# Edge ranking phase: write the dst-ordered edge list directly and rank it only when dst turns out unsorted

A Trainium2 kernel in raw Bass, reviewed for correctness before it was run.

## The reference

~~~python
import numpy as np
import jax
import jax.numpy as jnp
def _softmax(x, axis=-1):
    return jax.nn.softmax(x, axis=axis)
def _gelu(x):
    return jax.nn.gelu(x, approximate=True)
def _silu(x):
    return jax.nn.silu(x)
def _sigmoid(x):
    return jax.nn.sigmoid(x)
def _layernorm(x, axis=-1, eps=1e-05):
    m = jnp.mean(x, axis=axis, keepdims=True)
    v = jnp.var(x, axis=axis, keepdims=True)
    return (x - m) / jnp.sqrt(v + eps)
def _scatter_add(tgt, idx, src, axis=0):
    return tgt.at[idx].add(src)
def _segment_sum(src, seg, n):
    return jax.ops.segment_sum(src, seg, n)
kernel_name = 'mk_gnn_preln_d2_gnn_r32_3d8029'
def setup_inputs(seed: int=0):
    np.random.seed(seed)
    _w = jnp.asarray
    def _rec_inputs():
        import jax
        import jax.numpy as jnp
        _gk = jax.random.key(seed)
        x = -0.0003713 + 1 * jax.random.normal(jax.random.fold_in(_gk, 1), (50000, 256), jnp.float32)
        src = jax.random.randint(jax.random.fold_in(_gk, 2), (25000,), 0, 50000, jnp.int32)
        dst = jnp.minimum((50000 * jax.random.uniform(jax.random.fold_in(_gk, 3), (25000,)) ** 2.0).astype(jnp.int32), 49999)
        _o = jnp.argsort(dst, stable=True)
        src = src[_o]
        dst = dst[_o]
        return (x, src, dst)
    x, src, dst = _rec_inputs()
    def _L0_gnn_setup():
        import jax, jax.numpy as jnp
        import numpy as np
        HEAD = 8
        D = 128
        GIN = 256
        GOUT = 256
        N = 50000
        E = 25000
        def gt_layer(edge_index, embeds, qT, kT, vT, ln_s, ln_b):
            rows, cols = (edge_index[0], edge_index[1])
            n, d = embeds.shape
            hd = d // HEAD
            rowE = embeds[rows]
            colE = embeds[cols]
            q = (rowE @ qT).reshape(-1, HEAD, hd)
            k = (colE @ kT).reshape(-1, HEAD, hd)
            v = (colE @ vT).reshape(-1, HEAD, hd)
            att = jnp.clip(jnp.einsum('ehd,ehd->eh', q, k), -10.0, 10.0)
            expAtt = jnp.exp(att)
            attNorm = jax.ops.segment_sum(expAtt, rows, num_segments=n)[rows]
            att = expAtt / (attNorm + 1e-08)
            res = (att[..., None] * v).reshape(-1, d)
            agg = jax.ops.segment_sum(res, rows, num_segments=n)
            out = agg + embeds
            mu = jnp.mean(out, axis=-1, keepdims=True)
            var = jnp.mean((out - mu) ** 2, axis=-1, keepdims=True)
            return (out - mu) / jnp.sqrt(var + 1e-06) * ln_s + ln_b
        key = jax.random.key(seed)
        ks = jax.random.split(key, 16)
        def xavier(k, shape):
            lim = np.sqrt(6.0 / (shape[0] + shape[1]))
            return jax.random.uniform(k, shape, jnp.float32, -lim, lim)
        inp = {'x': jax.random.normal(ks[0], (N, GIN), jnp.float32), 'edge_index': jax.random.randint(ks[1], (2, E), 0, N, jnp.int64), 'W_P_w': xavier(ks[2], (GIN, D)), 'W_P_b': jnp.zeros((D,), jnp.float32), 'W_pos': jax.random.uniform(ks[3], (1, D), jnp.float32, -0.02, 0.02), 'q1': xavier(ks[4], (D, D)), 'k1': xavier(ks[5], (D, D)), 'v1': xavier(ks[6], (D, D)), 'ln1_s': jnp.ones((D,), jnp.float32), 'ln1_b': jnp.zeros((D,), jnp.float32), 'q2': xavier(ks[7], (D, D)), 'k2': xavier(ks[8], (D, D)), 'v2': xavier(ks[9], (D, D)), 'ln2_s': jnp.ones((D,), jnp.float32), 'ln2_b': jnp.zeros((D,), jnp.float32), 'inv_w': xavier(ks[10], (D, GOUT)), 'inv_b': jnp.zeros((GOUT,), jnp.float32)}
        return inp
    _L0_gnn_all = _L0_gnn_setup()
    _L0_gnn_in = {k: v for k, v in _L0_gnn_all.items() if k in ('W_P_w', 'W_P_b', 'W_pos', 'q1', 'k1', 'v1', 'ln1_s', 'ln1_b', 'q2', 'k2', 'v2', 'ln2_s', 'ln2_b', 'inv_w', 'inv_b')}
    del _L0_gnn_all
    def _L1_gnn_setup():
        import jax, jax.numpy as jnp
        import numpy as np
        EPS = 1e-12
        def l2_normalize_rows(x):
            nrm = jnp.sqrt(jnp.sum(x * x, axis=1, keepdims=True))
            return x / jnp.maximum(nrm, EPS)
        key = jax.random.key(seed)
        k1, k2, k3, k4 = jax.random.split(key, 4)
        n, din, dout, E = (3125, 256, 256, 50000)
        x = jax.random.normal(k1, (n, din), dtype=jnp.float32)
        edge_index = jax.random.randint(k2, (2, E), 0, n, dtype=jnp.int64)
        s = float(np.sqrt(6.0 / (din + dout)))
        W_gcn = jax.random.uniform(k3, (din, dout), jnp.float32, -s, s)
        b_gcn = jnp.zeros((dout,), jnp.float32)
        W_V = jax.random.uniform(k4, (din, dout), jnp.float32, -s, s)
        return {'x': x, 'edge_index': edge_index, 'W_gcn': W_gcn, 'b_gcn': b_gcn, 'W_V': W_V}
    _L1_gnn_all = _L1_gnn_setup()
    _L1_gnn_in = {k: v for k, v in _L1_gnn_all.items() if k in ('W_gcn', 'b_gcn', 'W_V')}
    del _L1_gnn_all
    return {'x': x, 'src': src, 'dst': dst, 'L0_gnn_W_P_w': _L0_gnn_in['W_P_w'], 'L0_gnn_W_P_b': _L0_gnn_in['W_P_b'], 'L0_gnn_W_pos': _L0_gnn_in['W_pos'], 'L0_gnn_q1': _L0_gnn_in['q1'], 'L0_gnn_k1': _L0_gnn_in['k1'], 'L0_gnn_v1': _L0_gnn_in['v1'], 'L0_gnn_ln1_s': _L0_gnn_in['ln1_s'], 'L0_gnn_ln1_b': _L0_gnn_in['ln1_b'], 'L0_gnn_q2': _L0_gnn_in['q2'], 'L0_gnn_k2': _L0_gnn_in['k2'], 'L0_gnn_v2': _L0_gnn_in['v2'], 'L0_gnn_ln2_s': _L0_gnn_in['ln2_s'], 'L0_gnn_ln2_b': _L0_gnn_in['ln2_b'], 'L0_gnn_inv_w': _L0_gnn_in['inv_w'], 'L0_gnn_inv_b': _L0_gnn_in['inv_b'], 'L1_gnn_W_gcn': _L1_gnn_in['W_gcn'], 'L1_gnn_b_gcn': _L1_gnn_in['b_gcn'], 'L1_gnn_W_V': _L1_gnn_in['W_V']}
def reference(x, src, dst, L0_gnn_W_P_w, L0_gnn_W_P_b, L0_gnn_W_pos, L0_gnn_q1, L0_gnn_k1, L0_gnn_v1, L0_gnn_ln1_s, L0_gnn_ln1_b, L0_gnn_q2, L0_gnn_k2, L0_gnn_v2, L0_gnn_ln2_s, L0_gnn_ln2_b, L0_gnn_inv_w, L0_gnn_inv_b, L1_gnn_W_gcn, L1_gnn_b_gcn, L1_gnn_W_V):
    import jax
    import jax.numpy as jnp
    def _L0_gnn_ref(x, edge_index, W_P_w, W_P_b, W_pos, q1, k1, v1, ln1_s, ln1_b, q2, k2, v2, ln2_s, ln2_b, inv_w, inv_b):
        import jax, jax.numpy as jnp
        import numpy as np
        HEAD = 8
        D = 128
        GIN = 256
        GOUT = 256
        N = 50000
        E = 25000
        def gt_layer(edge_index, embeds, qT, kT, vT, ln_s, ln_b):
            rows, cols = (edge_index[0], edge_index[1])
            n, d = embeds.shape
            hd = d // HEAD
            rowE = embeds[rows]
            colE = embeds[cols]
            q = (rowE @ qT).reshape(-1, HEAD, hd)
            k = (colE @ kT).reshape(-1, HEAD, hd)
            v = (colE @ vT).reshape(-1, HEAD, hd)
            att = jnp.clip(jnp.einsum('ehd,ehd->eh', q, k), -10.0, 10.0)
            expAtt = jnp.exp(att)
            attNorm = jax.ops.segment_sum(expAtt, rows, num_segments=n)[rows]
            att = expAtt / (attNorm + 1e-08)
            res = (att[..., None] * v).reshape(-1, d)
            agg = jax.ops.segment_sum(res, rows, num_segments=n)
            out = agg + embeds
            mu = jnp.mean(out, axis=-1, keepdims=True)
            var = jnp.mean((out - mu) ** 2, axis=-1, keepdims=True)
            return (out - mu) / jnp.sqrt(var + 1e-06) * ln_s + ln_b
        z = x @ W_P_w + W_P_b
        embeds = z + W_pos
        embeds = gt_layer(edge_index, embeds, q1, k1, v1, ln1_s, ln1_b)
        embeds = gt_layer(edge_index, embeds, q2, k2, v2, ln2_s, ln2_b)
        return embeds @ inv_w + inv_b
    def _L1_gnn_ref(x, edge_index, W_gcn, b_gcn, W_V):
        import jax, jax.numpy as jnp
        import numpy as np
        EPS = 1e-12
        def l2_normalize_rows(x):
            nrm = jnp.sqrt(jnp.sum(x * x, axis=1, keepdims=True))
            return x / jnp.maximum(nrm, EPS)
        n = x.shape[0]
        beta = 0.1
        H = l2_normalize_rows(x)
        XW = H @ W_gcn
        loop = jnp.arange(n, dtype=edge_index.dtype)
        src = jnp.concatenate([edge_index[0], loop])
        dst = jnp.concatenate([edge_index[1], loop])
        deg = jax.ops.segment_sum(jnp.ones_like(dst, dtype=XW.dtype), dst, num_segments=n)
        dinv = jax.lax.rsqrt(jnp.maximum(deg, 1e-30))
        norm = dinv[src] * dinv[dst]
        msg = XW[src] * norm[:, None]
        z_local = jax.ops.segment_sum(msg, dst, num_segments=n) + b_gcn
        HtH = H.T @ H
        z_global = beta / n * (H @ HtH @ W_V)
        out = jax.nn.relu(z_local + z_global)
        return l2_normalize_rows(out)
    edge_index = jnp.stack([src, dst])
    h = jnp.maximum(_layernorm(x, axis=-1), 0.0)
    x = x + _L0_gnn_ref(h, edge_index, L0_gnn_W_P_w, L0_gnn_W_P_b, L0_gnn_W_pos, L0_gnn_q1, L0_gnn_k1, L0_gnn_v1, L0_gnn_ln1_s, L0_gnn_ln1_b, L0_gnn_q2, L0_gnn_k2, L0_gnn_v2, L0_gnn_ln2_s, L0_gnn_ln2_b, L0_gnn_inv_w, L0_gnn_inv_b)
    h = jnp.maximum(_layernorm(x, axis=-1), 0.0)
    x = x + _L1_gnn_ref(h, edge_index, L1_gnn_W_gcn, L1_gnn_b_gcn, L1_gnn_W_V)
    return x
_drawn_inputs = setup_inputs
def setup_inputs(seed=0):
    import zlib
    import numpy as np
    out = dict(_drawn_inputs(seed))
    spreads = {'L0_gnn_W_P_b': (0.0, 0.1),
     'L0_gnn_ln1_s': (1.0, 0.2),
     'L0_gnn_ln1_b': (0.0, 0.1),
     'L0_gnn_ln2_s': (1.0, 0.2),
     'L0_gnn_ln2_b': (0.0, 0.1),
     'L0_gnn_inv_b': (0.0, 0.1),
     'L1_gnn_b_gcn': (0.0, 0.1)}
    factors = {'L0_gnn_W_pos': 5.813, 'L1_gnn_W_V': 8.0}
    for name, (base, spread) in spreads.items():
        noise = np.random.default_rng([zlib.crc32(name.encode()), seed]).standard_normal(out[name].shape)
        drawn = base * np.exp(spread * noise) if base else spread * noise
        out[name] = jnp.asarray(drawn.astype(out[name].dtype))
    for name, factor in factors.items():
        out[name] = (out[name] * factor).astype(out[name].dtype)
    return out
~~~

## The kernel before

This version passed the check below.

Parts that the change does not touch are left out, as marked.

~~~python
from contextlib import ExitStack
import concourse.bass as bass
from concourse import mybir
ALU = mybir.AluOpType
ACT = mybir.ActivationFunctionType
AX_X = mybir.AxisListType.X
F32 = mybir.dt.float32
BF16 = mybir.dt.bfloat16
I32 = mybir.dt.int32
P = 128
QUAD = 96
N = 50000
E = 25000
W = 256
D = 128
HEADS = 8
HD = D // HEADS
NT = -(-E // P)
EP = NT * P
HT = NT // 2
ET = 4
EG = NT // ET
G = 3
NG = N // (G * P)
TAIL = N - NG * G * P
DIG = 256
KEYS = DIG * DIG
EW = D + 4
XW = W + 8
LIST = EP + P
SKIP = 100000.0
EPS_X = 1e-5
EPS_E = 1e-6
EPS_ATT = 1e-8
EPS_L2 = 1e-12
BETA = 0.1
assert TAIL <= P and NT % (2 * ET) == ET and N <= KEYS
def need(eng, sem, count):
    if isinstance(count, int) and count <= 0:
        return
    eng.wait_ge(sem, count)
def pace(eng, passed, sem, count):
    if isinstance(count, int) and count <= 0:
        return
    eng.wait_ge(sem, count)
    eng.sem_inc(passed, 1)
def dma_count(g, slot, slots, per=16):
    return (g - slot) * (per // slots) + per
def phase_sems(nc, ctx, suffix=""):
# ... lines 50 to 53 left out
    def sem(name):
        held.append(nc.alloc_semaphore(name + suffix))
        return held[-1]
    ctx.callback(close)
    return sem
def run_steps(eng, step, total, lo, hi, unroll):
    assert (hi - lo) % unroll == 0
    for s in range(lo):
# ... lines 62 to 67 left out
def program(nc, x, src, dst, W_P_w, W_P_b, W_pos, q1, k1, v1, ln1_s, ln1_b, q2, k2, v2, ln2_s,
            ln2_b, inv_w, inv_b, W_gcn, b_gcn, W_V, out):
    def dram(name, shape, dt=F32):
        return nc.dram_tensor(name, shape, dt, kind="Internal").ap()
# ... lines 72 to 78 left out
    with ExitStack() as ctx:
        def sb(name, shape, dt=F32):
            return ctx.enter_context(nc.sbuf_tensor(name, shape, dt))
# ... lines 82 to 89 left out
        for name in ("keyI", "otherI", "finI"):
            c[name] = sb(name, [P, 2, NT], I32)
        weights(nc, c, W_P_w, W_P_b, W_pos, q1, k1, v1, ln1_s, ln1_b, q2, k2, v2, ln2_s, ln2_b,
                inv_w, inv_b, W_gcn, b_gcn, W_V)
# ... lines 94 to 100 left out
def weights(nc, c, W_P_w, W_P_b, W_pos, q1, k1, v1, ln1_s, ln1_b, q2, k2, v2, ln2_s, ln2_b,
            inv_w, inv_b, W_gcn, b_gcn, W_V):
    with ExitStack() as ctx:
        def sb(name, shape, dt=F32):
            return ctx.enter_context(nc.sbuf_tensor(name, shape, dt))
# ... lines 106 to 111 left out
        ps_bias = ctx.enter_context(nc.psum_tensor("ps_bias", [P, W], F32))
        ps_mean = ctx.enter_context(nc.psum_tensor("ps_mean", [P, W], F32))
        loaded = sem("weights_loaded")
        ones_set = sem("ones_set")
        ident_set = sem("ident_set")
# ... lines 117 to 135 left out
        def _(sp):
            for o, i in loads:
                sp.dma_start(o, i).then_inc(loaded, 16)
        @block.gpsimd
        def _(pool):
            pool.memset(c["ones"][:, :], 1.0).then_inc(ones_set, 1)
            pool.memset(c["eps"][:, 0:1], EPS_X)
            pool.memset(c["eps"][:, 1:2], EPS_E)
            pool.wait_ge(ones_set, 1)
            pool.affine_select(out=c["ident"][:, :], in_=c["ones"][:, :], compare_op=ALU.is_equal, fill=0.0,
                               base=0, pattern=[[1, P]], channel_multiplier=-1)
            pool.affine_select(out=c["e127"][:, :], in_=c["ones"][:, 0:1], compare_op=ALU.is_equal, fill=0.0,
                               base=1 - P, pattern=[[0, 1]], channel_multiplier=1).then_inc(ident_set, 1)
        @block.vector
        def _(dve):
            dve.wait_ge(loaded, 16 * len(loads))
            dve.wait_ge(ones_set, 1)
            dve.tensor_scalar(ln2b_all[:, :], c["ones"][:, :], ln2b_col[:, :], None, ALU.mult).then_inc(col_spread, 1)
            dve.tensor_tensor(c["bias0"][:, :], c["bias0"][:, :], pos_b[:, :], ALU.add)
            dve.wait_ge(bias_mm, 1)
            dve.tensor_tensor(c["bias2"][:, :], ps_bias[:, :], invb[:, :], ALU.add)
            dve.tensor_scalar(c["w2"][:, :], c["w2"][:, :], ln2s_col[:, :], None, ALU.mult).then_inc(scaled, 1)
            dve.wait_ge(mean_mm, 1)
            dve.scalar_tensor_tensor(out=c["w2c"][:, :], in0=ps_mean[:, :], scalar=-1.0 / D, in1=c["w2"][:, :],
                                     op0=ALU.mult, op1=ALU.add)
        @block.tensor
        def _(pe):
            pe.wait_ge(col_spread, 1)
            pe.matmul(ps_bias[:, :], ln2b_all[:, :], c["w2"][:, :], start=True, stop=True).then_inc(bias_mm, 1)
            pe.wait_ge(scaled, 1)
            pe.matmul(ps_mean[:, :], c["ones"][:, :], c["w2"][:, :], start=True, stop=True).then_inc(mean_mm, 1)
def rank_edges(nc, c, t):
    with ExitStack() as ctx:
        def sb(name, shape, dt=F32):
            return ctx.enter_context(nc.sbuf_tensor(name, shape, dt))
        def ps(name, shape):
            return ctx.enter_context(nc.psum_tensor(name, shape, F32))
        sem = phase_sems(nc, ctx)
        keyT = sb("keyT", [HT, 2, 2, P], I32)
        digT = sb("digT", [HT, 2, 2, 2, P], I32)
        keyTF = sb("keyTF", [HT, 3, 2, 2, P])
        ke = sb("ke", [P, 3, 2, NT])
        iota = sb("iota_digit", [P, DIG], BF16)
# ... lines 179 to 187 left out
        start = sb("start", [P, 2, 2, DIG])
        seen = sb("seen", [P, 2, 2, DIG])
        krow = sb("krow", [P, 2, ET * P])
        hrow = sb("hrow", [P, 2, ET * P])
        ohT = sb("onehotT", [P, 2, 2, ET * P])
        dupj = sb("dup_junk", [P, ET, ET * P])
        selj = sb("sel_junk", [P, ET, DIG])
        dup = sb("dup", [P, 2, ET])
        sel = sb("sel", [P, ET])
        pairs = sb("pairs", [P, NT, 2], I32)
        idx = sb("scatter_idx", [P, 2, ET], I32)
        pay = sb("scatter_pairs", [P, 2, ET, 2], I32)
        npcol = sb("npcol", [P, 2])
        off = sb("digit_off", [P, 2, ET * P])
        pos = sb("pos", [P, 2 * NT])
        sentinel = sb("sentinel", [2, 2], I32)
        hist = [ps(f"hist{i}", [P, 512]) for i in range(4)]
        rows = ps("rows", [P, ET, DIG])
        runs = [ps(f"runs{i}", [P, 512]) for i in range(2)]
        def chosen(slot, j):
            return hist[j // 2][:, (j % 2) * DIG:(j % 2 + 1) * DIG] if slot else rows[:, j, :]
        padded = sem("keys_padded")
        loaded = sem("keys_loaded")
        digits = sem("digits")
        floats = sem("floats")
        rows_stored = sem("key_rows_stored")
        consts = sem("rank_consts")
        turned = sem("keys_turned")
# ... lines 216 to 225 left out
        start_ready = sem("start_ready")
        krow_loaded = [sem(f"krow_loaded{i}") for i in range(2)]
        sp_passed = sem("rank_sp_passed")
        ohT_ready = sem("onehotT_ready")
        dup_ready = sem("dup_ready")
        rows_ready = sem("rows_ready")
        sel_ready = sem("sel_ready")
        oh2_ready = sem("onehot2_ready")
        run_ready = sem("run_ready")
        seen_ready = sem("seen_ready")
        pos_ready = sem("pos_ready")
        pairs_ready = sem("pairs_ready")
        idx_ready = sem("scatter_idx_ready")
        pool_passed = sem("rank_pool_passed")
        npcol_ready = sem("npcol_ready")
        off_ready = sem("digit_off_ready")
        pair_stored = [sem(f"pair_stored{i}") for i in range(2)]
        block = ctx.enter_context(nc.Block())
        def rank_steps(eng, step, l):
            for b in range(l * EG, l * EG + 3):
                step(b, b, l)
            with eng.Fori(l * EG + 3, (l + 1) * EG - 1, 2) as i:
                for u in range(2):
                    step(i + u, l * EG + 3 + u, l)
        @block.sync
        def _(sp):
            sp.wait_ge(padded, 1)
            full = (NT - 1) * P
            for l, a in enumerate((t["src"], t["dst"])):
                sp.dma_start(keyT[:, l, 0, :], a[0:HT * P].rearrange("(r c) -> r c", c=P)).then_inc(loaded, 16)
                sp.dma_start(keyT[0:HT - 1, l, 1, :], a[HT * P:full].rearrange("(r c) -> r c", c=P)).then_inc(loaded, 16)
                sp.dma_start(keyT[HT - 1:HT, l, 1, 0:E - full], a[full:E].rearrange("(r c) -> r c", r=1)).then_inc(loaded, 16)
            sp.wait_ge(floats, 2)
            for kind in range(2):
                for l in range(2):
                    sp.dma_start(t["DIGROW"][kind, l].rearrange("(a r c) -> r a c", a=2, c=P),
                                 keyTF[:, kind, l, :, :]).then_inc(rows_stored, 16)
            for l in range(2):
                sp.dma_start(t["SORTED"][l * LIST + EP:l * LIST + EP + 2, :], sentinel[:, :]).then_inc(rows_stored, 16)
            sp.wait_ge(rows_stored, 96)
            def step(b, m, l):
                pace(sp, sp_passed, dup_ready, b - 1)
                pace(sp, sp_passed, ohT_ready, b - 1)
                off = (b - l * EG) * (ET * P)
                for tile, kind in ((krow, 0), (hrow, 1)):
                    sp.dma_start(tile[:, m % 2, :], t["DIGROW"][kind, l, bass.ds(off, ET * P)].partition_broadcast(P)
                                 ).then_inc(krow_loaded[m % 2], 16)
            step(0, 0, 0)
            step(1, 1, 0)
            for l in range(2):
                if l == 1:
                    step(EG, EG, 1)
                    step(EG + 1, EG + 1, 1)
                lo = l * EG + 2
                with sp.Fori(lo, (l + 1) * EG - 2, 2) as i:
                    for u in range(2):
                        step(i + u, lo + u, l)
                step((l + 1) * EG - 1, (l + 1) * EG - 1, l)
            sp.wait_ge(aux_ready, 2)
            for k in range(2):
                sp.dma_start(t["AUX"][k].rearrange("(h p l) -> p h l", h=2, l=DIG), aux[:, k, :, :]).then_inc(aux_stored, 16)
            sp.wait_ge(aux_stored, 32)
        @block.gpsimd
        def _(pool):
            pool.iota(iota[:, :], [[1, DIG]], base=0, channel_multiplier=0, allow_small_or_imprecise_dtypes=True)
            for h in range(2):
                pool.iota(pcol[:, h:h + 1], [[0, 1]], base=h * P, channel_multiplier=1,
                          allow_small_or_imprecise_dtypes=True)
            pool.memset(onesw[:, :], 1.0)
            pool.memset(earlier[:, 0:(ET - 1) * P], 1.0)
            pool.affine_select(out=below[:, :], in_=c["ones"][:, :], compare_op=ALU.is_gt, fill=0.0,
                               base=0, pattern=[[1, P]], channel_multiplier=-1)
            pool.affine_select(out=earlier[:, (ET - 1) * P:], in_=c["ones"][:, :], compare_op=ALU.is_gt, fill=0.0,
                               base=0, pattern=[[-1, P]], channel_multiplier=1).then_inc(consts, 1)
            pace(pool, pool_passed, pairs_ready, 2)
            pace(pool, pool_passed, rows_stored, 96)
            def step(b, m, l):
                slot = m % 2
                if not isinstance(b, int) or b >= 2:
                    pool.wait_ge(pair_stored[slot], dma_count(b - 2, slot, 2, 16 * ET))
                    pool.sem_inc(pool_passed, 1)
                pace(pool, pool_passed, pos_ready, b + 1)
                pool.tensor_copy(idx[:, slot, :], pos[:, bass.ds(b * ET, ET)])
                pool.tensor_copy(pay[:, slot, :, :], pairs[:, bass.ds((b - l * EG) * ET, ET), :]).then_inc(idx_ready, 1)
                pace(pool, pool_passed, idx_ready, b + 1)
                for j in range(ET):
                    pool.indirect_dma_start(t["SORTED"][:, :], bass.IndirectOffsetOnAxis(idx[:, slot, j:j + 1], 0),
                                            pay[:, slot, j, :], None).then_inc(pair_stored[slot], 16)
            for l in range(2):
                rank_steps(pool, step, l)
            for i in range(2):
                pool.wait_ge(pair_stored[i], 16 * ET * EG)
        @block.vector
        def _(dve):
            dve.memset(sentinel[:, :], 2 * N)
            dve.memset(keyT[:, :, :, :], N).then_inc(padded, 1)
            dve.wait_ge(loaded, 96)
            dve.tensor_scalar(digT[:, 0, :, :, :], keyT[:, :, :, :], 8, None, ALU.logical_shift_right)
            dve.tensor_scalar(digT[:, 1, :, :, :], keyT[:, :, :, :], 255, None, ALU.bitwise_and).then_inc(digits, 1)
            dve.tensor_copy(keyTF[:, 0, :, :, :], keyT[:, :, :, :]).then_inc(floats, 1)
            dve.wait_ge(digits, 1)
            dve.tensor_copy(keyTF[:, 1, :, :, :], digT[:, 0, :, :, :]).then_inc(floats, 1)
            dve.tensor_copy(keyTF[:, 2, :, :, :], digT[:, 1, :, :, :]).then_inc(floats, 1)
            dve.wait_ge(ke_ready, 3)
            for l in range(2):
                dve.tensor_copy(pairs[:, :, l], ke[:, 0, l, :]).then_inc(pairs_ready, 1)
            dve.wait_ge(consts, 1)
            dve.tensor_scalar(npcol[:, :], pcol[:, :], -1.0, None, ALU.mult).then_inc(npcol_ready, 1)
            def onehots(tile, j, l, ready):
                for d in range(2):
                    o = dve.tensor_scalar(oh[:, j, d, :], iota[:, :], ke[:, 1 + d, l, bass.ds(tile, 1)], None, ALU.is_equal)
                o.then_inc(ready, 1)
            def count_tiles(base_tile, l, first):
                for j in range(ET):
                    n = base_tile + j + l * NT
                    if not first:
                        need(dve, oh_used, n + 1 - ET)
                    onehots(base_tile + j, j, l, oh_ready)
            for l in range(2):
                count_tiles(0, l, l == 0)
                with dve.Fori(ET, NT - 2 * ET + 1, ET) as i:
                    count_tiles(i, l, False)
                count_tiles(NT - ET, l, False)
# ... lines 349 to 354 left out
            dve.tensor_scalar(aux[:, 0, :, :], cnt[:, 0, :, :], 0.0, None, ALU.is_equal).then_inc(aux_ready, 1)
            dve.tensor_scalar(aux[:, 1, :, :], cnt[:, 1, :, :], 1.0, 1e-30, ALU.add, ALU.max).then_inc(aux_root, 1)
            for l in range(2):
                for h in range(2):
                    o = dve.tensor_tensor_scan(inc[:, l, h, :], onesw[:, :], cnt[:, l, h, :], 0.0, ALU.mult, ALU.add)
            o.then_inc(scanned, 1)
            dve.wait_ge(aux_root, 2)
            dve.reciprocal(aux[:, 1, :, :], aux[:, 1, :, :]).then_inc(aux_ready, 1)
            dve.wait_ge(base_mm, 1)
            dve.tensor_copy(base[:, 0:2], rows[:, 0, 0:2]).then_inc(base_ready, 1)
            dve.tensor_scalar(base[:, 2:4], rows[:, 0, 2:4], float(LIST), None, ALU.add).then_inc(base_ready, 1)
            dve.wait_ge(base_ready, 2)
            dve.wait_ge(scanned, 1)
            for l in range(2):
                for h in range(2):
                    o = dve.scalar_tensor_tensor(out=start[:, l, h, :], in0=inc[:, l, h, :],
                                                 scalar=base[:, 2 * l + h:2 * l + h + 1], in1=cnt[:, l, h, :],
                                                 op0=ALU.add, op1=ALU.subtract)
            o.then_inc(start_ready, 1)
            def place(b, m):
                slot = m % 2
                need(dve, rows_ready, b + 1)
                need(dve, oh2_ready, (b + 1) * ET)
                need(dve, pos_ready, b)
                for j in range(ET):
                    o = dve.tensor_tensor_reduce(out=selj[:, j, :], in0=chosen(slot, j), in1=oh[:, slot * ET + j, 1, :],
                                                 scale=1.0, scalar=0.0, op0=ALU.mult, op1=ALU.add,
                                                 accum_out=sel[:, j:j + 1])
                o.then_inc(sel_ready, 1)
                need(dve, sel_ready, b + 1)
                need(dve, dup_ready, b + 1)
                dve.tensor_tensor(pos[:, bass.ds(b * ET, ET)], sel[:, :], dup[:, slot, :], ALU.add).then_inc(pos_ready, 1)
            def step(b, m, l):
                slot = m % 2
                tile = (b - l * EG) * ET
                need(dve, run_ready, b - 1)
                for j in range(ET):
                    onehots(tile + j, slot * ET + j, l, oh2_ready)
                dve.wait_ge(krow_loaded[slot], dma_count(b, slot, 2, 32))
                need(dve, pos_ready, b - 1)
                need(dve, dup_ready, b)
                for j in range(ET):
                    w = (j + 1) * P
                    o = dve.scalar_tensor_tensor(out=dupj[:, j, 0:w], in0=krow[:, slot, 0:w],
                                                 scalar=ke[:, 0, l, bass.ds(tile + j, 1)],
                                                 in1=earlier[:, (ET - 1 - j) * P:], op0=ALU.is_equal,
                                                 op1=ALU.mult, accum_out=dup[:, slot, j:j + 1])
                o.then_inc(dup_ready, 1)
                if not isinstance(b, int) or b >= 1:
                    place(b - 1, m - 1)
            dve.wait_ge(start_ready, 1)
            for l in range(2):
                rank_steps(dve, step, l)
            place(2 * EG - 1, 2 * EG - 1)
        @block.scalar
        def _(act):
            for kind in range(3):
                act.wait_ge(turned, kind + 1)
                nc.scalar.copy(ke[:, kind, :, :].rearrange("p l t -> p (l t)"), hist[kind][:, 0:2 * NT]).then_inc(ke_ready, 1)
            act.wait_ge(aux_root, 1)
            nc.scalar.activation(aux[:, 1, :, :], aux[:, 1, :, :], ACT.Sqrt).then_inc(aux_root, 1)
            act.wait_ge(npcol_ready, 1)
            def step(b, m, l):
                slot = m % 2
                if not isinstance(b, int) or b >= 1:
                    need(act, run_ready, b)
                    need(act, rows_ready, b - 1)
                    for h in range(2):
                        o = nc.scalar.copy(seen[:, slot, h, :], runs[h][:, 0:DIG])
                    o.then_inc(seen_ready, 1)
                act.wait_ge(krow_loaded[slot], dma_count(b, slot, 2, 32))
                need(act, ohT_ready, b)
                need(act, rows_ready, b - 1)
                for h in range(2):
                    o = nc.scalar.activation(off[:, h, :], hrow[:, slot, :], ACT.Square, bias=npcol[:, h:h + 1])
                o.then_inc(off_ready, 1)
                need(act, off_ready, b + 1)
                nc.scalar.activation(ohT[:, slot, :, :], off[:, :, :], ACT.Relu, bias=c["ones"][:, 0:1],
                                     scale=-1.0).then_inc(ohT_ready, 1)
            for l in range(2):
                rank_steps(act, step, l)
        @block.tensor
        def _(pe):
            for kind in range(3):
                pe.wait_ge(floats, kind + 1)
                for l in range(2):
                    for a in range(2):
                        at = (l * 2 + a) * HT
                        o = pe.transpose(hist[kind][:, at:at + HT], keyTF[:, kind, l, a, :], c["ident"][0:HT, 0:HT])
                o.then_inc(turned, 1)
            pe.wait_ge(ke_ready, 3)
            def count(base_tile, l, first, last):
                for j in range(ET):
                    n = base_tile + j + l * NT
                    need(pe, oh_ready, n + 1)
                    for h in range(2):
                        o = pe.matmul(hist[2 * l + h][:, 0:DIG], oh[:, j, 0, h * P:(h + 1) * P], oh[:, j, 1, :],
                                      start=first and j == 0, stop=last and j == ET - 1)
                    o.then_inc(oh_used, 1)
            for l in range(2):
                count(0, l, True, False)
                with pe.Fori(ET, NT - 2 * ET + 1, ET) as i:
                    count(i, l, False, False)
                count(NT - ET, l, False, True)
            pe.wait_ge(scanned, 1)
            pe.wait_ge(consts, 1)
            for l in range(2):
                pe.matmul(rows[:, 0, 2 * l:2 * l + 1], below[:, :], inc[:, l, 0, DIG - 1:DIG], start=True, stop=True)
                pe.matmul(rows[:, 0, 2 * l + 1:2 * l + 2], below[:, :], inc[:, l, 1, DIG - 1:DIG], start=True, stop=False)
                o = pe.matmul(rows[:, 0, 2 * l + 1:2 * l + 2], c["ones"][:, :], inc[:, l, 0, DIG - 1:DIG],
                              start=False, stop=True)
            o.then_inc(base_mm, 1)
            pe.wait_ge(start_ready, 1)
            def step(b, m, l):
# ... lines 469 to 472 left out
                for h in range(2):
                    if first:
                        pe.matmul(runs[h][:, 0:DIG], c["ident"][:, :], start[:, l, h, :], start=True, stop=False,
                                  skip_group_check=True)
                    for j in range(ET):
                        o = pe.matmul(runs[h][:, 0:DIG], oh[:, slot * ET + j, 0, h * P:(h + 1) * P],
                                      oh[:, slot * ET + j, 1, :], start=False, stop=j == ET - 1, skip_group_check=True)
                o.then_inc(run_ready, 1)
                need(pe, ohT_ready, b + 1)
                need(pe, sel_ready, b - 1)
                table = start[:, l, :, :] if first else seen[:, slot, :, :]
                for j in range(ET):
                    for h in range(2):
                        o = pe.matmul(chosen(slot, j), ohT[:, slot, h, j * P:(j + 1) * P], table[:, h, :],
                                      start=(h == 0 and j % 2 == 0), stop=(h == 1), skip_group_check=True)
                o.then_inc(rows_ready, 1)
            for l in range(2):
                rank_steps(pe, step, l)
def spread(row, p, n, w):
    return row[0:p, :].unsqueeze(1).to_broadcast([p, n, w])
def dense_embed(nc, c, t):
    UN = 8
    LO, HI = 16, 128
    A, B, Z, L, M, X, R, H, T = range(9)
    STEPS = NG + 1 + T
    with ExitStack() as ctx:
        def sb(name, shape, dt=F32):
            return ctx.enter_context(nc.sbuf_tensor(name, shape, dt))
        def ps(name, shape):
            return ctx.enter_context(nc.psum_tensor(name, shape, F32))
# ... lines 503 to 575 left out
        def exists(g):
            return not isinstance(g, int) or 0 <= g <= NG
        def shape(g):
            return (TAIL, 1) if isinstance(g, int) and g == NG else (P, G)
        def nodes(ap, g):
            p, n = shape(g)
            return ap[bass.ds(g * (P * G), p * n), :].rearrange("(p k) c -> p k c", k=n)
        def stored(eng, sems, g, m, passed=None):
            if not isinstance(g, int) or g >= 4:
                eng.wait_ge(sems[m % 4], dma_count(g - 4, m % 4, 4))
                if passed is not None:
                    eng.sem_inc(passed, 1)
        def measured(s):
            return not isinstance(s, int) or 0 <= s <= NG + X
        @block.sync
        def _(sp):
# ... lines 592 to 622 left out
            for stores in (e0_stored, e1_stored, x2_stored):
                for i in range(4):
                    sp.wait_ge(stores[i], 16 * len(range(i, NG + 1, 4)))
        @block.gpsimd
        def _(pool):
# ... lines 628 to 633 left out
            def step(s, m):
                g, mg = s - Z, m - Z
                if exists(g):
                    p, n = shape(g)
                    xs = xt[0:p, mg % UN, 0:n, :]
                    pace(pool, pool_passed, h0_ready, g + 1)
                    pool.tensor_tensor(xs, xs, spread(c["bias2"], p, n, W), ALU.add).then_inc(xb_ready, 1)
                    stored(pool, e0_stored, g, mg, pool_passed)
                    pool.tensor_copy(e0[0:p, mg % 4, 0:n, D], aux[0:p, 1, bass.ds(g * G, n)]).then_inc(e0_aux, 1)
# ... lines 643 to 655 left out
                if exists(g):
# ... lines 657 to 664 left out
                    pace(pool, pool_passed, e1_scaled, g + 1)
                    pool.tensor_tensor(es, es, spread(c["ln1b"], p, n, D), ALU.add).then_inc(e1_ready, 1)
            run_steps(pool, step, STEPS, LO, HI, UN)
        @block.vector
        def _(dve):
            def stats(tile, place, p, n):
                for j in range(n):
                    o = dve.bn_stats(st[0:p, place, j, :], tile[:, j, :])
                o.then_inc(stat[place], 1)
            def mean_var(place, m, p, n, g):
                need(dve, stat[place], g + 1)
                dve.sem_inc(dve_passed, 1)
# ... lines 677 to 895 left out
def unpack_lists(nc, c, t):
    with ExitStack() as ctx:
        def sb(name, shape, dt=F32):
            return ctx.enter_context(nc.sbuf_tensor(name, shape, dt))
# ... lines 900 to 905 left out
        turn = [ctx.enter_context(nc.psum_tensor(f"turn{i}", [P, 512], F32)) for i in range(3)]
# ... lines 907 to 916 left out
        def _(sp):
            for l in range(2):
                for off, tile in ((0, pairT), (1, nextT)):
                    at = l * LIST + off
                    sp.dma_start(tile[:, l, :, :, :], t["SORTED"][at:at + EP, :].rearrange(
                        "(a r c) k -> r a (c k)", a=2, c=P).rearrange("r a (c k) -> r a c k", k=2)).then_inc(loaded, 16)
            sp.wait_ge(floats, 2)
            for l in range(2):
# ... lines 925 to 927 left out
        def _(dve):
            dve.wait_ge(loaded, 64)
            for kind, tile, who in ((0, pairT, (0, 1)), (1, pairT, (1, 0)), (2, nextT, (0, 1))):
                for l in range(2):
# ... lines 932 to 940 left out
            dve.wait_ge(fin_ready, 1)
            dve.tensor_scalar(skip[:, :, :], c["fin"][:, :, :], -SKIP, SKIP, ALU.mult, ALU.add).then_inc(skip_ready, 1)
            dve.wait_ge(skip_ready, 1)
            dve.tensor_tensor(c["finI"][:, :, :], skip[:, :, :], ek[:, 0, :, :], ALU.add)
# ... lines 945 to 958 left out
def edge_attention(nc, c, t, layer):
    last = layer == 2
    UN, LO, HI = 8, 13, 45
    B, A, C, D_, E, F, H, K, T = 1, 2, 3, 4, 5, 6, 7, 8, 9
    SC = 9 if last else 7
    XG = 4
    END = EG + (K if last else F)
    STEPS = EG + SC
    VW = D + HEADS
    table = t["E1"] if last else t["E0"]
    wt = c["qkv2"] if last else c["qkv1"]
    L = f"_{layer}"
    with ExitStack() as ctx:
        def sb(name, shape, dt=F32):
            return ctx.enter_context(nc.sbuf_tensor(name + L, shape, dt))
        def ps(name, shape):
            return ctx.enter_context(nc.psum_tensor(name + L, shape, F32))
# ... lines 976 to 983 left out
        S = sb("same_src", [P, 2, ET, P])
# ... lines 985 to 1054 left out
        def _(pool):
            bound = pool.to_reg(N - 1)
            def gather(tile, slot, source, kind, islot, loaded):
                for j in range(ET):
                    pool.indirect_dma_start(tile[:, slot, j, :], None, source[:, :],
                                            bass.IndirectOffsetOnAxis(idx[:, islot, kind, j:j + 1], 0)
                                            ).then_inc(loaded[slot], 16)
            def step(s, m):
                if exists(s):
# ... lines 1064 to 1100 left out
            for k in range(4):
                pool.wait_ge(new_stored[k], 16 * ET * len(range(k, EG, 4)))
        @block.vector
        def _(dve):
            def stats(tile, place, m, done, g):
                for j in range(ET):
                    o = dve.bn_stats(st[:, place, j, :], tile[:, j, :])
# ... lines 1108 to 1113 left out
            def step(s, m):
# ... lines 1115 to 1127 left out
                if exists(gd):
                    need(dve, carry_ready, (gd + 1) * ET)
                    dve.tensor_scalar(den[:, 0, :, :], ps_a[:, :, D:VW], EPS_ATT, None, ALU.add).then_inc(den_ready, 1)
                    need(dve, den_ready, gd + 1)
                    dve.reciprocal(den[:, 1, :, :], den[:, 0, :, :]).then_inc(rec_ready, 1)
# ... lines 1133 to 1150 left out
                if exists(ga):
                    need(dve, qk_ready, ga + 1)
                    need(dve, exp_ready, ga - 1)
                    dve.tensor_reduce(att[:, a2, :], qk[:, :, :].rearrange("p j (h d) -> p (j h) d", h=HEADS),
                                      AX_X, ALU.add).then_inc(att_ready, 1)
                    need(dve, att_ready, ga + 1)
                    dve.tensor_scalar(att[:, a2, :], att[:, a2, :], -10.0, 10.0, ALU.max, ALU.min).then_inc(clip_ready, 1)
# ... lines 1158 to 1181 left out
                if exists(gd):
                    need(dve, avg_ready, gd + 1)
                    need(dve, n_ready, gd - 1)
                    dve.tensor_tensor(emb[:, d2, :, :], avg[:, :, :], rrow[:, md % 8, :, 0:D], ALU.add).then_inc(emb_ready, 1)
                    need(dve, emb_ready, gd + 1)
                    tail = stats(emb[:, d2, :, :], 0, m, stat, gd)
                if not last:
                    g, mg = s - F, m - F
                    if exists(g):
# ... lines 1191 to 1199 left out
                        dve.tensor_tensor(e1[:, mg % 4, :, 0:D], e1s[:, p2, :, :], spread(c["ln1b"], P, ET, D),
                                          ALU.add).then_inc(new_ready, 1)
                    elif exists(gd):
                        tail.then_inc(mv_ready, 1)
                else:
# ... lines 1205 to 1226 left out
                    if exists(g):
# ... lines 1228 to 1232 left out
                        dve.tensor_tensor(x2[:, mg % 4, :, 0:W], ps_kv[:, :, :, :].rearrange("p j k d -> p j (k d)"),
                                          xr[:, mg % 4, :, :], ALU.add).then_inc(x2_ready, 1)
                        need(dve, x2_ready, g + 1)
                        tail = stats(x2[:, mg % 4, :, 0:W], 1, m, x2_stat, g)
# ... lines 1237 to 1386 left out
def dense_gcn(nc, c, t):
    UN, LO, HI = 8, 8, 128
    B, V, M, Z, Q, O = 0, 1, 2, 3, 4, 5
    AHEAD = 2
    with ExitStack() as ctx:
        def sb(name, shape, dt=F32):
            return ctx.enter_context(nc.sbuf_tensor("n_" + name, shape, dt))
        def ps(name, shape):
            return ctx.enter_context(nc.psum_tensor("n_" + name, shape, F32))
# ... lines 1396 to 1424 left out
        def _(sp):
# ... lines 1426 to 1440 left out
            for k in range(4):
                sp.wait_ge(o_stored[k], 16 * len(range(k, NG + 1, 4)))
        @block.vector
        def _(dve):
            dve.wait_ge(m_mm, 1)
            dve.tensor_scalar(c["wv"][:, :, :], ps_z[:, 0, 0:2, :], BETA / N, None, ALU.mult).then_inc(wv_ready, 1)
            dve.wait_ge(wv_ready, 1)
            dve.tensor_tensor(wsum[:, :, :], c["wv"][:, :, :], c["wg"][:, :, :], ALU.add).then_inc(wsum_ready, 1)
            def step(s, m):
                g, mg = s - V, m - V
# ... lines 1451 to 1456 left out
                if exists(g):
# ... lines 1458 to 1460 left out
                    dve.tensor_tensor(zb[0:p, mg % 2, 0:n, :], ps_z[0:p, mg % 2, 0:n, :], spread(c["bg"], p, n, W),
                                      ALU.add).then_inc(zb_ready, 1)
                g, mg = s - O, m - O
                if exists(g):
# ... lines 1465 to 1541 left out
def edge_gcn(nc, c, t):
    UN, LO, HI = 8, 12, 44
    B, A, C, V, M, Q, O, SC = 1, 2, 3, 4, 5, 6, 7, 8
    STEPS = EG + SC
    with ExitStack() as ctx:
        def sb(name, shape, dt=F32):
            return ctx.enter_context(nc.sbuf_tensor("g_" + name, shape, dt))
        def ps(name, shape):
            return ctx.enter_context(nc.psum_tensor("g_" + name, shape, F32))
# ... lines 1551 to 1557 left out
        S = sb("same_dst", [P, 2, ET, P])
# ... lines 1559 to 1595 left out
        def _(pool):
            bound = pool.to_reg(N - 1)
            def gather(tile, slot, kind, islot, loaded):
                for j in range(ET):
                    pool.indirect_dma_start(tile[:, slot, j, :], None, t["X2"][:, :],
                                            bass.IndirectOffsetOnAxis(idx[:, islot, kind, j:j + 1], 0)
                                            ).then_inc(loaded[slot], 16)
            def step(s, m):
                if exists(s):
# ... lines 1605 to 1630 left out
            for k in range(4):
                pool.wait_ge(new_stored[k], 16 * ET * len(range(k, EG, 4)))
        @block.vector
        def _(dve):
            def step(s, m):
# ... lines 1636 to 1691 left out
                if exists(g):
                    need(dve, z_mm, g + 1)
                    need(dve, z_ready, g - 1)
                    dve.tensor_tensor(zb[:, mg % 2, :, :], ps_z[:, :, :], spread(c["bg"], P, ET, W), ALU.add).then_inc(zb_ready, 1)
            run_steps(dve, step, EG + O, LO, HI, UN)
        @block.scalar
# ... lines 1698 to 1783 left out
_INS = ['x', 'src', 'dst', 'L0_gnn_W_P_w', 'L0_gnn_W_P_b', 'L0_gnn_W_pos', 'L0_gnn_q1', 'L0_gnn_k1', 'L0_gnn_v1',
        'L0_gnn_ln1_s', 'L0_gnn_ln1_b', 'L0_gnn_q2', 'L0_gnn_k2', 'L0_gnn_v2', 'L0_gnn_ln2_s', 'L0_gnn_ln2_b',
        'L0_gnn_inv_w', 'L0_gnn_inv_b', 'L1_gnn_W_gcn', 'L1_gnn_b_gcn', 'L1_gnn_W_V']
_OUTS = [((50000, 256), 'float32')]
def kernel(**inputs):
# ... lines 1789 to 1794 left out
    for name in _INS:
        a = _np.ascontiguousarray(inputs[name])
        arrays[f"in_{name}_dram"] = a
        args.append(nc.dram_tensor(f"in_{name}_dram", a.shape, _mybir.dt.from_np(a.dtype), kind="ExternalInput").ap())
    for i, (shape, dtype) in enumerate(_OUTS):
        dt = _mybir.dt.from_np(_np.dtype(dtype))
        args.append(nc.dram_tensor(f"out_{i}_dram", shape, dt, kind="ExternalOutput").ap())
# ... lines 1802 to 1806 left out
~~~

## The change

The ranking phase builds two sorted edge lists, one by src and one by dst, with a counting sort and an indirect scatter. The dst input normally arrives already sorted, so this version stores the (src, dst) pairs in input order as list 1. It compares every dst with its successor, sums the falls across partitions with a ones matmul, and turns the sum into an integer flag in SBUF. Each engine loads that flag and enters the second half of the ranking only when it is positive, so the general case still works.

~~~diff
--- before.py
+++ after.py
@@ -196,8 +196,14 @@
         sel = sb("sel", [P, ET])
         pairs = sb("pairs", [P, NT, 2], I32)
         idx = sb("scatter_idx", [P, 2, ET], I32)
         pay = sb("scatter_pairs", [P, 2, ET, 2], I32)
+        nextT = sb("next_dst", [HT, 2, P], I32)
+        nextTF = sb("next_dst_f", [HT, 2, P])
+        falls = sb("falls", [HT, 2, P])
+        fallen = sb("fallen", [HT, 1])
+        unsorted = sb("unsorted", [P, 1], I32)
+        pairT = sb("pairs_by_row", [HT, 2, P, 2], I32)
         npcol = sb("npcol", [P, 2])
         off = sb("digit_off", [P, 2, ET * P])
         pos = sb("pos", [P, 2 * NT])
         sentinel = sb("sentinel", [2, 2], I32)
@@ -234,36 +240,52 @@
         run_ready = sem("run_ready")
         seen_ready = sem("seen_ready")
         pos_ready = sem("pos_ready")
         pairs_ready = sem("pairs_ready")
+        pairT_ready = sem("pairs_by_row_ready")
+        next_ready = sem("next_dst_ready")
+        falls_ready = sem("falls_ready")
+        fallen_ready = sem("fallen_ready")
+        fallen_mm = sem("fallen_mm")
+        unsorted_ready = sem("unsorted_ready")
         idx_ready = sem("scatter_idx_ready")
         pool_passed = sem("rank_pool_passed")
         npcol_ready = sem("npcol_ready")
         off_ready = sem("digit_off_ready")
         pair_stored = [sem(f"pair_stored{i}") for i in range(2)]
         block = ctx.enter_context(nc.Block())
+        def if_unsorted(eng):
+            eng.wait_ge(unsorted_ready, 1)
+            return eng.If(eng.value_load(unsorted[0:1, 0:1]) > 0)
         def rank_steps(eng, step, l):
             for b in range(l * EG, l * EG + 3):
                 step(b, b, l)
             with eng.Fori(l * EG + 3, (l + 1) * EG - 1, 2) as i:
                 for u in range(2):
                     step(i + u, l * EG + 3 + u, l)
         @block.sync
         def _(sp):
-            sp.wait_ge(padded, 1)
+            sp.wait_ge(padded, 2)
             full = (NT - 1) * P
             for l, a in enumerate((t["src"], t["dst"])):
                 sp.dma_start(keyT[:, l, 0, :], a[0:HT * P].rearrange("(r c) -> r c", c=P)).then_inc(loaded, 16)
                 sp.dma_start(keyT[0:HT - 1, l, 1, :], a[HT * P:full].rearrange("(r c) -> r c", c=P)).then_inc(loaded, 16)
                 sp.dma_start(keyT[HT - 1:HT, l, 1, 0:E - full], a[full:E].rearrange("(r c) -> r c", r=1)).then_inc(loaded, 16)
+            a = t["dst"]
+            sp.dma_start(nextT[:, 0, :], a[1:1 + HT * P].rearrange("(r c) -> r c", c=P)).then_inc(loaded, 16)
+            sp.dma_start(nextT[0:HT - 1, 1, :], a[1 + HT * P:1 + full].rearrange("(r c) -> r c", c=P)).then_inc(loaded, 16)
+            sp.dma_start(nextT[HT - 1:HT, 1, 0:E - full - 1], a[full + 1:E].rearrange("(r c) -> r c", r=1)).then_inc(loaded, 16)
+            sp.wait_ge(pairT_ready, 2)
+            sp.dma_start(t["SORTED"][LIST:LIST + EP, :].rearrange("(a r c) k -> r a (c k)", a=2, c=P).rearrange(
+                "r a (c k) -> r a c k", k=2), pairT[:, :, :, :]).then_inc(rows_stored, 16)
             sp.wait_ge(floats, 2)
             for kind in range(2):
                 for l in range(2):
                     sp.dma_start(t["DIGROW"][kind, l].rearrange("(a r c) -> r a c", a=2, c=P),
                                  keyTF[:, kind, l, :, :]).then_inc(rows_stored, 16)
             for l in range(2):
                 sp.dma_start(t["SORTED"][l * LIST + EP:l * LIST + EP + 2, :], sentinel[:, :]).then_inc(rows_stored, 16)
-            sp.wait_ge(rows_stored, 96)
+            sp.wait_ge(rows_stored, 112)
             def step(b, m, l):
                 pace(sp, sp_passed, dup_ready, b - 1)
                 pace(sp, sp_passed, ohT_ready, b - 1)
                 off = (b - l * EG) * (ET * P)
@@ -271,17 +293,19 @@
                     sp.dma_start(tile[:, m % 2, :], t["DIGROW"][kind, l, bass.ds(off, ET * P)].partition_broadcast(P)
                                  ).then_inc(krow_loaded[m % 2], 16)
             step(0, 0, 0)
             step(1, 1, 0)
-            for l in range(2):
-                if l == 1:
-                    step(EG, EG, 1)
-                    step(EG + 1, EG + 1, 1)
+            def rest(l):
                 lo = l * EG + 2
                 with sp.Fori(lo, (l + 1) * EG - 2, 2) as i:
                     for u in range(2):
                         step(i + u, lo + u, l)
                 step((l + 1) * EG - 1, (l + 1) * EG - 1, l)
+            rest(0)
+            with if_unsorted(sp):
+                step(EG, EG, 1)
+                step(EG + 1, EG + 1, 1)
+                rest(1)
             sp.wait_ge(aux_ready, 2)
             for k in range(2):
                 sp.dma_start(t["AUX"][k].rearrange("(h p l) -> p h l", h=2, l=DIG), aux[:, k, :, :]).then_inc(aux_stored, 16)
             sp.wait_ge(aux_stored, 32)
@@ -297,9 +321,9 @@
                                base=0, pattern=[[1, P]], channel_multiplier=-1)
             pool.affine_select(out=earlier[:, (ET - 1) * P:], in_=c["ones"][:, :], compare_op=ALU.is_gt, fill=0.0,
                                base=0, pattern=[[-1, P]], channel_multiplier=1).then_inc(consts, 1)
             pace(pool, pool_passed, pairs_ready, 2)
-            pace(pool, pool_passed, rows_stored, 96)
+            pace(pool, pool_passed, rows_stored, 112)
             def step(b, m, l):
                 slot = m % 2
                 if not isinstance(b, int) or b >= 2:
                     pool.wait_ge(pair_stored[slot], dma_count(b - 2, slot, 2, 16 * ET))
@@ -310,26 +334,39 @@
                 pace(pool, pool_passed, idx_ready, b + 1)
                 for j in range(ET):
                     pool.indirect_dma_start(t["SORTED"][:, :], bass.IndirectOffsetOnAxis(idx[:, slot, j:j + 1], 0),
                                             pay[:, slot, j, :], None).then_inc(pair_stored[slot], 16)
-            for l in range(2):
-                rank_steps(pool, step, l)
+            rank_steps(pool, step, 0)
             for i in range(2):
-                pool.wait_ge(pair_stored[i], 16 * ET * EG)
+                pool.wait_ge(pair_stored[i], 16 * ET * len(range(i, EG, 2)))
+            with if_unsorted(pool):
+                rank_steps(pool, step, 1)
+                for i in range(2):
+                    pool.wait_ge(pair_stored[i], 16 * ET * EG)
         @block.vector
         def _(dve):
             dve.memset(sentinel[:, :], 2 * N)
             dve.memset(keyT[:, :, :, :], N).then_inc(padded, 1)
-            dve.wait_ge(loaded, 96)
+            dve.memset(nextT[:, :, :], N).then_inc(padded, 1)
+            dve.wait_ge(loaded, 144)
             dve.tensor_scalar(digT[:, 0, :, :, :], keyT[:, :, :, :], 8, None, ALU.logical_shift_right)
             dve.tensor_scalar(digT[:, 1, :, :, :], keyT[:, :, :, :], 255, None, ALU.bitwise_and).then_inc(digits, 1)
             dve.tensor_copy(keyTF[:, 0, :, :, :], keyT[:, :, :, :]).then_inc(floats, 1)
+            for l in range(2):
+                dve.tensor_copy(pairT[:, :, :, l], keyT[:, l, :, :]).then_inc(pairT_ready, 1)
+            dve.tensor_copy(nextTF[:, :, :], nextT[:, :, :]).then_inc(next_ready, 1)
             dve.wait_ge(digits, 1)
             dve.tensor_copy(keyTF[:, 1, :, :, :], digT[:, 0, :, :, :]).then_inc(floats, 1)
             dve.tensor_copy(keyTF[:, 2, :, :, :], digT[:, 1, :, :, :]).then_inc(floats, 1)
             dve.wait_ge(ke_ready, 3)
             for l in range(2):
                 dve.tensor_copy(pairs[:, :, l], ke[:, 0, l, :]).then_inc(pairs_ready, 1)
+            dve.wait_ge(next_ready, 1)
+            dve.tensor_tensor(falls[:, :, :], keyTF[:, 0, 1, :, :], nextTF[:, :, :], ALU.is_gt).then_inc(falls_ready, 1)
+            dve.wait_ge(falls_ready, 1)
+            dve.tensor_reduce(fallen[:, :], falls[:, :, :].rearrange("r a c -> r (a c)"), AX_X, ALU.add).then_inc(fallen_ready, 1)
+            dve.wait_ge(fallen_mm, 1)
+            dve.tensor_copy(unsorted[:, :], runs[0][:, 0:1]).then_inc(unsorted_ready, 1)
             dve.wait_ge(consts, 1)
             dve.tensor_scalar(npcol[:, :], pcol[:, :], -1.0, None, ALU.mult).then_inc(npcol_ready, 1)
             def onehots(tile, j, l, ready):
                 for d in range(2):
@@ -399,14 +436,16 @@
                                                  scalar=ke[:, 0, l, bass.ds(tile + j, 1)],
                                                  in1=earlier[:, (ET - 1 - j) * P:], op0=ALU.is_equal,
                                                  op1=ALU.mult, accum_out=dup[:, slot, j:j + 1])
                 o.then_inc(dup_ready, 1)
-                if not isinstance(b, int) or b >= 1:
+                if m != l * EG:
                     place(b - 1, m - 1)
             dve.wait_ge(start_ready, 1)
-            for l in range(2):
-                rank_steps(dve, step, l)
-            place(2 * EG - 1, 2 * EG - 1)
+            rank_steps(dve, step, 0)
+            place(EG - 1, EG - 1)
+            with if_unsorted(dve):
+                rank_steps(dve, step, 1)
+                place(2 * EG - 1, 2 * EG - 1)
         @block.scalar
         def _(act):
             for kind in range(3):
                 act.wait_ge(turned, kind + 1)
@@ -430,10 +469,11 @@
                 o.then_inc(off_ready, 1)
                 need(act, off_ready, b + 1)
                 nc.scalar.activation(ohT[:, slot, :, :], off[:, :, :], ACT.Relu, bias=c["ones"][:, 0:1],
                                      scale=-1.0).then_inc(ohT_ready, 1)
-            for l in range(2):
-                rank_steps(act, step, l)
+            rank_steps(act, step, 0)
+            with if_unsorted(act):
+                rank_steps(act, step, 1)
         @block.tensor
         def _(pe):
             for kind in range(3):
                 pe.wait_ge(floats, kind + 1)
@@ -441,8 +481,10 @@
                     for a in range(2):
                         at = (l * 2 + a) * HT
                         o = pe.transpose(hist[kind][:, at:at + HT], keyTF[:, kind, l, a, :], c["ident"][0:HT, 0:HT])
                 o.then_inc(turned, 1)
+            pe.wait_ge(fallen_ready, 1)
+            pe.matmul(runs[0][:, 0:1], c["ones"][0:HT, :], fallen[:, :], start=True, stop=True).then_inc(fallen_mm, 1)
             pe.wait_ge(ke_ready, 3)
             def count(base_tile, l, first, last):
                 for j in range(ET):
                     n = base_tile + j + l * NT
@@ -485,10 +527,11 @@
                     for h in range(2):
                         o = pe.matmul(chosen(slot, j), ohT[:, slot, h, j * P:(j + 1) * P], table[:, h, :],
                                       start=(h == 0 and j % 2 == 0), stop=(h == 1), skip_group_check=True)
                 o.then_inc(rows_ready, 1)
-            for l in range(2):
-                rank_steps(pe, step, l)
+            rank_steps(pe, step, 0)
+            with if_unsorted(pe):
+                rank_steps(pe, step, 1)
 def spread(row, p, n, w):
     return row[0:p, :].unsqueeze(1).to_broadcast([p, n, w])
 def dense_embed(nc, c, t):
     UN = 8
~~~

## The check

The check is the build for the chip, then a run in the instruction-level simulator with its race detector on. The run must end, and the outputs must be finite and agree with the reference within bounds. The ways it can end:

A. it passes
B. a data race: two accesses to the same memory (SBUF, PSUM or DRAM) that nothing orders, a PSUM bank conflict among them
C. a semaphore race: a wait that different increments can meet, or an increment or clear that is not ordered with a wait and can change what the wait sees
D. deadlock or hang: instructions wait on each other for ever, whether the build finds the cycle, the simulator stops, or the run times out
E. NaN or inf turns up in an output or on the way
F. wrong values: finite, but they differ from the reference by more than the check allows
G. a read of memory that was never written or still holds another tile's data, or an access out of bounds
H. the build refuses the kernel: no space, an operand or instruction that the hardware rules do not allow, or a check of the builder such as low-precision accumulation
I. the chip stops the program with an error

## The review, before the run

Constants: NT = 196, HT = 98, EP = 25088, EG = 49, `full` = 24960, E - full = 40.

**The branch, the riskiest place.** All five engines call `if_unsorted`, which waits `unsorted_ready` ≥ 1 and then runs `value_load(unsorted[0:1, 0:1])`. The only writer is the DVE copy that carries that increment, and DVE waits on it too. All five read the same word, so they agree. The drawn dst is sorted, so every engine skips. The question is whether anything outside the branch needs something inside it.
- DVE: `place(48)` used to run in step 49. It is now called explicitly before the branch, and `if m != l * EG` stops a second call. It needs `rows_ready` 49, `oh2_ready` 196 and `dup_ready` 49, all produced by steps 0 to 48, and `sel_ready` 49, whose last increment the call makes itself.
- Pool: step 48 needs `pos_ready` 49, which that call gives. The drain waits 64·25 = 1600 and 64·24 = 1536, matching 25 even and 24 odd steps. The taken path ends at 3136 per slot, also right.
- SP: `rest(0)` covers steps 2 to 47 in the loop and then 48, so `krow_loaded` reaches what DVE and ACT need. The `aux_ready` wait lies outside the branch.
- ACT and the visible part of the PE step wait only on counts from their own or earlier steps. No l = 0 step needs step 49.

**Flag chain and deadlock.** DVE waits `ke_ready` 3, which comes from ACT after `turned` 3, and PE issues those transposes before it waits `fallen_ready`. DVE then waits `fallen_mm`. PE needs nothing from DVE in between except `fallen_ready`. There is no cycle.

**Read-after-write on DVE.** The VectorE skill page says program order alone does not make this safe. `falls` reads `keyTF` kind 0, ordered through `floats`, `turned` and `ke_ready`. It reads `nextTF` after `next_ready`, and the reduce waits `falls_ready`.

**PSUM.** `runs[0]` is a full bank. PE writes column 0, and DVE reads it after `fallen_mm`. PE next writes that bank after `start_ready`, which DVE raises later in its own stream. That write has `start=True`, which by the PSUM skill page clears the written-bits of the bank, so nothing is left over from the flag.

**Loads.** Nine DMAs give 144. `padded` 2 covers both memsets before any load. The shifted slices hold 12544, 12416 and 39 elements, ending exactly at E. The pads compare dst[24999] > N and N > N, both false, so sorted input gives a zero sum. `nextT` is fully initialised.

**Direct list.** `pairT[:, :, :, l]` takes `keyT[:, l, :, :]`, giving (src, dst), the same order as `pairs`. Edge a·12544 + r·128 + c goes to that row of list 1, which is where a stable rank would send it. Pads are (N, N) at the end. The two sentinel rows lie past EP, so they do not overlap.

**DRAM ordering.** SP issues 1 + 4 + 2 stores, and both SP and Pool wait `rows_stored` 112 before row loads or scatters. Even if the scatter counts as touching all of `SORTED`, it follows the direct store. Waiting for the full count is what the DMA skill page requires.

**Shapes and space.** The ones[0:98] by fallen[98, 1] matmul is fp32 with one output column, a form already used for `base`. The store's layout mirrors the load in `unpack_lists`. The new tiles take about 5 KiB per partition. Six more semaphores are small against the 256 on the core, of which some are reserved.

**Numerics.** Keys are below 2^24, and a 0/1 sum of at most 25088 is exact in fp32 and in the int32 cast.

**Least trust.** `eng.If` over `eng.value_load` on five raw engine streams, with loops inside the untaken body, is new to this kernel. The listing does not show how the builder and race detector treat it. Unseen tensor names in `unpack_lists` are a smaller doubt.

Chances: A 88%, B 3%, C 2%, D 2%, E 0.5%, F 1%, G 0.5%, H 2.5%, I 0.5%.

Forecast: A

## The result

The version passed the check.

## Which parts matter

Each of these was run through the same check:

- the change without its part at lines 301 to 322 (from `pace(pool, pool_passed, rows_stored, 96)`) of the kernel before: deadlocked ("DeadlockException: Deadlock detected! / simulate(): machine quiescent with 50 timeline(s) still parked — deadlock: /   core 0 I-127: parked on SemWait { wait: SyncWait { sync_type: semaphore, id: 100, ant_name: Some("keys_padded"), wait_mode: sem_ge_imm, wait_value: Some(2), wait_reg: None }, receive_overhead_ns: 0 }")
- the change without its part at lines 326 to 408 (from `dve.wait_ge(digits, 1)`) of the kernel before: deadlocked ("DeadlockException: Deadlock detected! / simulate(): machine quiescent with 10 timeline(s) still parked — deadlock: /   core 0 I-137: parked on SemWait { wait: SyncWait { sync_type: semaphore, id: 130, ant_name: Some("pairs_by_row_ready"), wait_mode: sem_ge_imm, wait_value: Some(2), wait_reg: None }, receive_overhead_ns: 0 }")

## Why

The review's forecast of A held. The drawn dst is sorted by `setup_inputs`, so by the code the flag is zero and every engine skips its conditional body. The passing run therefore exercises the sorted path.

**The path after the skip.** Nothing outside the branch may wait on an increment made inside it.
- For b = 0 to 48, Pool needs `pos_ready` of b + 1, so step 48 needs 49.
- In the kernel before, `place(48)` came from DVE step 49. The change calls `place(EG - 1, EG - 1)` before `if_unsorted(dve)`. Without that call `pos_ready` would stop at 48 on sorted input and Pool would hang (not run on its own).
- Pool's drain uses `len(range(i, EG, 2))`, which gives 25 and 24 steps, so 1600 and 1536. Keeping the old count of 3136 before the branch would wait for scatters that are skipped (not run on its own).
- The counting of list 1 stays unconditional. `aux` and `inc` are made from `cnt`, and both are used whichever way the branch goes.

**The flag.** `unsorted` has one writer, which raises `unsorted_ready`, and `if_unsorted` waits for that before `value_load`. All engines read the same word, which is never rewritten, so they agree. On DVE, the reduce waits `falls_ready`, and `falls` waits `next_ready`. The VectorE skill page says issue order alone does not make such a same-engine read safe.

**Order around the flag matmul.** DVE waits `ke_ready` 3 before computing `falls`. That needs ACT's copies, which need the PE transposes. PE issues those transposes before `pe.wait_ge(fallen_ready, 1)`. Putting that wait first would close a cycle (not run). `runs[0]` is free again before its real use, because PE rewrites it only after `start_ready`, which DVE raises later in its stream than the copy of the flag.

**Counts at the start.** `padded` reaches 2 from the two memsets, `loaded` reaches 144 from nine DMAs, and `rows_stored` reaches 112 from seven. Two runs bear on the start of the phase, one on `padded` and one on the new `pairT_ready`; neither tests the totals of `loaded` or `rows_stored`.
- Without the part from line 301, SP is parked at its first wait in `rank_edges`, `keys_padded` ≥ 2. That part holds the `nextT` memset with the second increment, so only one remains. By the code, DVE comes to its own wait on `loaded` only after the `keyT` memset, and SP has issued no load.
- Without the part from line 326, SP is parked on `pairs_by_row_ready` ≥ 2. That wait stands before the stores of the key rows. The two `pairT` copies that increment it are in the removed part, so nothing can release SP.

**Values.** `nextT` is filled with N first. Its 39 loaded elements in the last row end at E, so the comparisons at the end are dst[24999] > N and N > N, both false. A stable rank of sorted keys is the input order, which is what `pairT` stores.

**Not settled.** Both removals are coarse and stop at the first missing semaphore. They say nothing about the branch, the drain counts or `place`. The body for unsorted dst was built but, by the drawn inputs, not executed. The guard `m != l * EG` that keeps `place(48)` from running twice there, and the 3136 drain, rest on reading alone.

## On a chip

The pass leaves open how the register load of the flag and the branch behave on all five engines of a chip, and the run for unsorted dst; nothing shown covers either. The semaphores between dependent VectorE instructions in the flag chain are what the VectorE skill page asks for on silicon.

## The review in hindsight

The review was right. The step that decided it was asking "whether anything outside the branch needs something inside it" and answering engine by engine. It found that `place(48)` had moved out of step 49, that Pool needs `pos_ready` 49, and that the drain counts are 1600 and 1536. Its account of the `padded` total fits the run without the part from line 301. The run without the part from line 326 stopped on `pairs_by_row_ready`, which the review does not discuss, and neither run tests the `rows_stored` total.

One limit is real. It calls the taken path's drain "also right", which agrees with the code, and it notes that every engine skips on the drawn input, but it does not say that the check therefore leaves that path unexecuted. It also does not state that list 1 must still be counted because `aux` depends on it, though it does note that the `aux_ready` wait lies outside the branch.

## What to carry to other kernels

When work moves under a runtime branch, list every wait outside the branch and check that its count is reached with the body skipped, including work that used to be finished by the next stage's first step. When a new buffer adds an increment to an existing semaphore, raise the producer and the waiter together: the run that kept the wait for `padded` 2 but lost the second memset deadlocked there. A new semaphore needs the same care: the run without the `pairT` copies deadlocked at the wait for them. A check whose input always skips the branch says little about the body, so the body's counts need their own trace or their own input.
